# A change to a kernel

A Trainium2 kernel in raw Bass. Each change is traced through the code before it is run; then its result is given, and at the end why.

## The inputs

From the reference program:

~~~python
kernel_name = 'mk_conv_attn_hybrid_d2_conv_nchw128_4fc5e9'
~~~

The reference program's inputs, by name, type and shape:

~~~text
x: float32 [4, 128, 64, 64]
L0_conv_w1: float32 [64, 128]
L0_conv_b1: float32 [64]
L0_conv_a1: float32 []
L0_conv_w2: float32 [64, 128]
L0_conv_b2: float32 [64]
L0_conv_a2: float32 []
L0_conv_wa: float32 [128, 128]
L0_conv_ba: float32 [128]
L0_conv_aa: float32 []
L1_ffn_W: float32 [128, 128]
L1_ffn_V: float32 [128, 128]
L1_ffn_gamma: float32 [128]
L1_ffn_beta: float32 [128]
~~~

## The kernel

This version passes the check below. Parts that the changes do not touch are left out, as marked.

~~~python
import concourse.bass as bass
from concourse import mybir
from contextlib import ExitStack
from math import log
F32 = mybir.dt.float32
F16 = mybir.dt.float16
I32 = mybir.dt.int32
ACT = mybir.ActivationFunctionType
ALU = mybir.AluOpType
AX = mybir.AxisListType
def hybrid_kernel(nc, x, w1, b1, a1, w2, b2, a2, wa, ba, aa, W, V, gamma, beta, out):
    B, C, T = x.shape
    CH = w1.shape[0]
    BLK = 512
    NB = T // BLK
    NP = T // 256
    GROUP = C // 32
    HALF = BLK // 2
    LIFT = 6.0 * log(2.0)
    INV = 2.0 ** 16
    MROW = 64.0
    ROWMAX = float(C) ** 0.5
    LEN = 16
    CHUNKS = T // LEN
    WARM = 12
    COLS = B * CHUNKS
    NG = 4
    GC = COLS // NG
    CLOSE = 2.0 ** -18
    assert C == 128 and CH == 64 and T == 4096 and B == 4 and CHUNKS == COLS // NG
    with ExitStack() as ctx:
        def sb(name, shape, dt=F32):
            return ctx.enter_context(nc.sbuf_tensor(name, shape, dt))
        def signal(name):
            return ctx.enter_context(nc.semaphore(name))
        X = sb("X", [C, B * T])
        REG = sb("REG", [C, 32768])
        def f32(at, n):
            return REG[:, at:at + n]
        def f16(at, n):
            return REG[:, at:at + n // 2].bitcast(F16)
        SET = 12288
# ... lines 43 to 52 left out
        WORK = 2 * SET
# ... lines 54 to 61 left out
        WX_SLOT = [1, 3, 0, 2]
# ... lines 63 to 77 left out
        lift = sb("lift", [C, 2])
# ... lines 79 to 91 left out
        part_max = scratch[:, 3, 0:16]
# ... lines 93 to 101 left out
        y_began, z_buf = [scratch[:, 2 * j:2 * j + 2, :].rearrange("p a c -> p (a c)") for j in range(2)]
        gap = sb("gap", [C, 4])
        flag = sb("flag", [1, 1], I32)
        PS = ctx.enter_context(nc.psum_tensor("PS", [C, 8 * BLK], F32))
        def bank(j, n=1):
            return PS[:, j * BLK:(j + n) * BLK]
        o_bank, mx_bank, small_bank = bank(4), bank(5, 2), bank(7)
# ... lines 109 to 124 left out
        relu_done = signal("relu_done")
# ... lines 126 to 128 left out
        key_split = signal("key_split")
        query_split = signal("query_split")
        value_copied = signal("value_copied")
        value_split = signal("value_split")
        mx_ready = signal("mx_ready")
        mx_read = signal("mx_read")
# ... lines 135 to 142 left out
        lo_ready = signal("lo_ready")
        pv_done = signal("pv_done")
# ... lines 145 to 163 left out
        lane_done = [signal(f"lane_done{l}") for l in lanes]
# ... lines 165 to 183 left out
        def cols(b, q):
            return bass.ds(b * T + q * BLK, BLK)
        def blk(q):
            return bass.ds(q * BLK, BLK)
        wx_steps = wx.rearrange("p (n s) -> p n s", s=LEN)
        GUESS = float(0x5f3759df)
        RSQRT = 12
        STEPS = RSQRT + 2
        LAG = 2
        def jobs(m, ib):
            found = []
            if B - 1 <= m < 2 * B - 1:
                found.append((0, "tokens", m - (B - 1), ib, (m - (B - 1)) * NB + ib))
            elif m == 2 * B - 1 and not (isinstance(ib, int) and ib < LAG):
                found.append((0, "ffn", B - 1, ib - LAG, B * NB + ib - LAG))
            if m > B:
                found.append((1, "ffn", m - B - 1, ib, (m - B - 1) * NB + ib))
            return found
        LAST = [(0, B - 1, NB - 2, B * NB + NB - LAG), (1, B - 1, NB - 1, (B - 1) * NB)]
        LEAD = 24
        PAUSE = NB - 2
        def max_unit(m, ib, p):
            block, unit = (ib + 1, p + 8) if p < 8 else (ib + 2, p - 8)
            if isinstance(block, int) and block >= NB:
                m, block = m + 1, block - NB
            return (m, block, unit) if m < B else None
        def ffn_job(l, j):
            return j - B * NB if l == 0 else j
        def wx_cols(b, q):
            return bass.ds(WX_SLOT[b] * T + q * BLK, BLK)
        def after(m):
            return 6 if m < B else 7
        def before(m, ib):
            return (m, ib - 1) if not isinstance(ib, int) or ib else (m - 1, NB - 1)
        SEQ = CHUNKS - 1
        def state(s):
            if s >= WARM:
                return ys[:, s - WARM, :]
            return y_began if s == WARM - 1 else ys[:, LEN // 2 + s % 2, :]
        def last_sum(b):
            first = WX_SLOT[b] * CHUNKS
            return (X[:, b * T:(b + 1) * T].rearrange("p (k s) -> p k s", s=LEN),
                    ys[:, :, first:first + CHUNKS].rearrange("p s k -> p k s"))
        def seq_cols(buf, s, k):
            return buf[:, s, :].rearrange("p (b k) -> p b k", b=B)[:, :, bass.ds(k, 1)]
        @block.sync
        def _(sp):
# ... lines 231 to 260 left out
        W_LOADS = 16 * (8 + 3 + 3 + 3)
        @block.tensor
        def _(pe):
# ... lines 264 to 269 left out
            last.then_inc(w_turned, 1)
            nc.tensor.matmul(small_bank[:, 0:3], ones[0:1, :], a_row[0:1, 0:3], start=True, stop=True) \
                .then_inc(w_turned, 1)
            pe.wait_ge(w_ready, 1)
            pe.wait_ge(alpha_ready, 1)
            def gn_group(b):
                if b:
                    pe.wait_ge(m_ready, (b - 1) * NB + 2)
                pe.wait_ge(gn_sums, b + 1)
                nc.tensor.matmul(small_bank[:, 0:2], group_mean[:, :], gn_ms[:, :], start=True, stop=True) \
                    .then_inc(gn_mean, 1)
            def gn_biases(b):
                if b:
                    pe.wait_ge(m_ready, (b - 1) * NB + PAUSE + 1)
                pe.wait_ge(gn_scaled, b + 1)
                shift = gn_w[:, 3:4]
                nc.tensor.matmul(small_bank[:, 0:1], w1_t, shift, start=True, stop=True)
                nc.tensor.matmul(small_bank[:, 1:2], w2_t, shift, start=True, stop=True)
                nc.tensor.matmul(small_bank[0:1, 128:256], shift, wa_t, start=True, stop=True).then_inc(gn_shift, 1)
            def prepare(b):
                gn_biases(b)
                pe.wait_ge(gn_done, b + 1)
                if b:
                    done = ((b - 1) * NB + PAUSE) * 16
                    pe.wait_ge(full_ready, done + 1)
                    pe.wait_ge(mx_read, done + LEAD)
                for q in range(NB):
                    h, x_q = q % 2, X[:, b * T + q * BLK:b * T + (q + 1) * BLK]
                    pe.wait_ge(relu_done, b * NB + q)
                    nc.tensor.matmul(proj_bank[3 * h], w_s[:, 0, :], x_q, start=True, stop=True) \
                        .then_inc(proj_done, 1)
                    nc.tensor.matmul(proj_bank[3 * h + 1], w_s[:, 1, :], x_q, start=True, stop=True) \
                        .then_inc(proj_done, 1)
                    for t in range(4):
                        o = proj_bank[3 * h + 2][:, t * C:(t + 1) * C]
                        nc.tensor.matmul(o, x_q[:, t * 128:(t + 1) * 128], w_s[:, 2, :], start=True, stop=False)
                        last = nc.tensor.matmul(o, ones[0:1, :], ba_s, start=False, stop=True)
                    last.then_inc(proj_done, 1)
                pe.wait_ge(query_split, (b + 1) * NB + 2)
                pe.wait_ge(value_split, (b + 1) * NB + 2)
            def max_scores(b, ib, p):
                v = b * 128 + ib * 16 + p
                pe.wait_ge(mx_read, v)
                for t in range(2):
                    last = nc.tensor.matmul(mx_bank[:, t * BLK:(t + 1) * BLK],
                                            query_a[b % 2][:, bass.ds(ib * BLK + p // 4 * 128, 128)],
                                            key_a[b % 2][:, (p % 4 * 2 + t) * BLK:(p % 4 * 2 + t + 1) * BLK],
                                            start=True, stop=True)
                last.then_inc(mx_ready, 1)
            def turn_max(g):
                pe.wait_ge(max_found, g + 1)
                nc.tensor.transpose(small_bank[0:4, 0:128], tile_max, ident[:, :]).then_inc(max_turned, 1)
            def products(m):
                s = m % 2
                if m < B:
                    return [(key_a[s], query_a[s], C), (key_b[s], query_b[s], CH + 2)], value_hi[s], value_lo[s]
                return [(u_hi[s], u_hi[s], C), (u_hi[s], u_lo[s], C), (u_lo[s], u_hi[s], C)], t_hi[s], t_lo[s]
            def scores(m, ib, p):
                n = m * 128 + ib * 16 + p
                score_terms = products(m)[0]
                if m < B and p == 0:
                    pe.wait_ge(m_moved, 32 * (m * NB + ib + 1))
                pe.wait_ge(full_ready, n)
                for t in range(2):
                    j = 2 * p + t
                    for k, (key, query, rows) in enumerate(score_terms):
                        last = nc.tensor.matmul(bank(p % 2 * 2 + t), key[0:rows, j * 128:(j + 1) * 128],
                                                query[0:rows, blk(ib)], start=(k == 0),
                                                stop=(k == len(score_terms) - 1))
                last.then_inc(scores_ready, 1)
            def weigh(m, ib, p):
# ... lines 341 to 345 left out
                for v in (v_hi, v_lo):
                    for t in range(2):
                        j = 2 * p + t
                        nc.tensor.matmul(o_bank, v[:, j * 128:(j + 1) * 128], p_hi[p % 4][:, t * BLK:(t + 1) * BLK],
                                         start=(p == 0 and t == 0 and v is v_hi), stop=False)
                pe.wait_ge(lo_ready, n + 2)
                for t in range(2):
# ... lines 353 to 370 left out
            def turn_inverse(m, ib):
                pe.wait_ge(inv_ready, m * NB + ib + 1)
                nc.tensor.transpose(small_bank[0:4, 0:128], inv_sum, ident[:, :]).then_inc(inv_turned, 1)
            def spread_inverse(m, ib):
                pe.wait_ge(inv_split, m * NB + ib + 1)
                for t in range(4):
                    for part in (inv_hi, inv_lo):
                        last = nc.tensor.matmul(small_bank[:, t * 128:(t + 1) * 128],
                                                ident16[0:4, t:t + 1].broadcast_to([4, C]), part,
                                                start=part is inv_hi, stop=part is inv_lo)
                last.then_inc(inv_spread, 1)
            def lane_turn(l, x_q, j, staged):
                if staged:
                    pe.wait_ge(lane_staged[l], j + 1)
                pe.wait_ge(lane_stored[l], j)
                for t in range(4):
                    last = nc.tensor.transpose(bank(lane_bank[l])[:, t * 128:(t + 1) * 128],
                                               x_q[:, t * 128:(t + 1) * 128], ident[:, :])
                last.then_inc(lane_turned[l], 1)
            def lane_return(l, j):
                pe.wait_ge(lane_normed[l], j + 1)
                for t in range(4):
                    last = nc.tensor.transpose(bank(lane_bank[l])[:, t * 128:(t + 1) * 128],
                                               lane_t[l][:, t * 128:(t + 1) * 128], ident[:, :])
                last.then_inc(lane_back[l], 1)
            def lane_product(l, kind, b, q, j):
                if kind == "tokens":
                    pe.wait_ge(t_lo_ready, j + 1)
                    turned = bank(lane_bank[l]).bitcast(F16)
                    for part, src in enumerate((t_hi, t_lo)):
                        for t in range(4):
                            last = nc.tensor.transpose(turned[:, part * BLK + t * 128:part * BLK + (t + 1) * 128],
                                                       src[b % 2][:, bass.ds(q * BLK + t * 128, 128)],
                                                       ident16[:, :])
                else:
                    pe.wait_ge(lane_copied[l], ffn_job(l, j) + 1)
                    last = nc.tensor.matmul(bank(lane_bank[l]), W_t, lane_x[l], start=True, stop=True)
                last.then_inc(lane_done[l], 1)
            def attend(m, follows):
                def body(ib):
                    has_before = follows or not isinstance(ib, int) or ib > 0
                    resumes = m + 1 < B and isinstance(ib, int) and ib == PAUSE
                    pm, pb = before(m, ib)
                    nb = m * NB + ib
                    chained = m < B - 1 or m == B - 1 and not (isinstance(ib, int) and ib == NB - 1)
                    others = []
                    if m < B - 1 and not (isinstance(ib, int) and ib == 0):
                        others.append((gn_scaled, m + 2))
                    for l, kind, b, q, j in jobs(m, ib):
                        if l == 0:
                            others.append((lane_normed[l], j + 1))
                    for p in range(NP):
                        scores(m, ib, p)
                        unit = max_unit(m, ib, p)
                        if unit:
                            max_scores(*unit)
                        if p >= 2:
                            weigh(m, ib, p - 2)
                        elif has_before and not resumes:
                            weigh(pm, pb, NP + p - 2)
                        if has_before:
                            if p == after(m):
                                column_sums(pm, pb, others)
                            if p == after(m) + 2 and pm < B:
                                turn_inverse(pm, pb)
                            if p == after(m) + 4 and pm < B:
                                spread_inverse(pm, pb)
                        norms_next = m + 1 < B and isinstance(ib, int) and ib == 0
                        if p == 12 and chained:
                            pe.wait_ge(o_normed, nb + 1)
                            turn_max(nb + 1)
                        for l, kind, b, q, j in jobs(m, ib):
                            if p == 2 + 6 * l:
                                lane_turn(l, lane_x[l], j, True)
                            if p == 13 and kind == "ffn":
                                if l == 0:
                                    pe.wait_ge(o_normed, nb + 1)
                                lane_return(l, j)
                            if p == 15:
                                if kind == "tokens":
                                    pe.wait_ge(o_normed, nb + 1)
                                    if chained:
                                        pe.wait_ge(m_ready, nb + 2)
                                lane_product(l, kind, b, q, j)
                        if p == NP - 1 and norms_next:
                            gn_group(m + 1)
                body(0)
                if m < B:
                    with pe.Fori(1, PAUSE) as ib:
                        body(ib)
                    if m + 1 < B:
                        weigh(m, PAUSE - 1, NP - 2)
                        weigh(m, PAUSE - 1, NP - 1)
                        prepare(m + 1)
                    body(PAUSE)
                    body(PAUSE + 1)
                else:
                    first = LAG if m == 2 * B - 1 else 1
                    for ib in range(1, first):
                        body(ib)
                    with pe.Fori(first, NB) as ib:
                        body(ib)
            def finish(m):
                weigh(m, NB - 1, NP - 2)
                weigh(m, NB - 1, NP - 1)
                column_sums(m, NB - 1, [(lane_stored[0], B * NB + NB - LAG)])
            gn_group(0)
            prepare(0)
            for v in range(LEAD):
                max_scores(0, v // 16, v % 16)
                if v == 17:
                    turn_max(0)
            for m in range(2 * B):
                if m >= B:
                    pe.wait_ge(lane_stored[0], (m - B + 1) * NB)
                attend(m, follows=m > 0)
            finish(2 * B - 1)
            pe.wait_ge(x_updated, 2 * B * NB)
            for l, b, q, j in LAST:
                lane_turn(l, X[:, b * T + q * BLK:b * T + (q + 1) * BLK], j, False)
            for l, b, q, j in LAST:
                lane_return(l, j)
            for l, b, q, j in LAST:
                lane_product(l, "ffn", b, q, j)
            pe.wait_ge(bn_ready, 1)
            for s in range(1, WARM + LEN):
                for g in range(NG):
                    gs = slice(g * GC, (g + 1) * GC)
                    prev = state(s - 1)[:, gs]
                    pe.wait_ge(y_ready[g], s)
                    if s == WARM:
                        pe.wait_ge(start_set, 1)
                    nc.tensor.matmul(bank(g)[:, 0:GC], V_t, prev, start=True, stop=True) \
                        .then_inc(vy_ready[g], 1)
            pe.wait_ge(gap_ready, 1)
            nc.tensor.transpose(small_bank[0:1, 0:128], gap[:, 0:1], ident[:, :]).then_inc(gap_max, 1)
            pe.wait_ge(flag_ready, 1)
            far = pe.value_load(flag[0:1, 0:1], min_val=0, max_val=1)
            DONE = WARM + LEN
            with pe.If(far > 0):
                with pe.Fori(0, SEQ) as k:
                    for s in range(LEN):
                        prev = seq_cols(ys, (s - 1) % LEN, k + (1 if s else 0))
                        pe.wait_ge(y_ready[0], DONE + k * LEN + s)
                        nc.tensor.matmul(bank(0)[:, 0:B], V_t, prev, start=True, stop=True) \
                            .then_inc(vy_ready[0], 1)
        @block.scalar
        def _(act):
            act.sem_inc(relu_done, 1)
            act.sem_inc(full_ready, 1)
            act.wait_ge(w_turned, 1)
# ... lines 522 to 526 left out
            def prepare(b):
                s = b % 2
                act.wait_ge(gn_done, b + 1)
                if b:
                    done = ((b - 1) * NB + PAUSE) * 16
                    act.wait_ge(pv_done, done + 3)
                    act.wait_ge(lo_ready, done + 1)
                    act.wait_ge(sum_added, done + 1)
                else:
                    act.wait_ge(alpha_ready, 1)
                def copy_query(q, h):
                    act.wait_ge(act_done, b * NB + q + 2)
                    nc.scalar.activation(query_a[s][:, blk(q)], pos[h][0], ACT.Copy).then_inc(query_copied, 1)
                def pair(i):
                    for h in range(2):
                        q = 2 * i + h
                        n = b * NB + q
                        src = proj_bank[3 * h:3 * h + 3]
                        act.wait_ge(query_split, n + 1)
                        act.wait_ge(value_split, n + 1)
                        for j in range(3):
                            act.wait_ge(proj_done, 3 * n + j + 2)
                            nc.scalar.activation(pos[h][j], src[j], ACT.Relu, bias=bias_s[:, j:j + 1] if j < 2 else 0.0)
                        if not isinstance(q, int) or q:
                            copy_query(q - 1, 1 - h)
                        act.wait_ge(act_done, n + 1)
                        for j in range(3):
                            last = nc.scalar.activation(neg[j], src[j], ACT.Relu, scale=-1.0,
                                                        bias=bias_s[:, 2 + j:3 + j] if j < 2 else 0.0)
                        last.then_inc(relu_done, 1)
                pair(0)
                with act.Fori(1, NB // 2) as i:
                    pair(i)
                copy_query(NB - 1, 1)
            def lane_stage(l, kind, b, q, j):
                act.wait_ge(x_updated, ((B if kind == "ffn" else 0) + b) * NB + q + 1)
                act.wait_ge(lane_done[l], j)
                nc.scalar.activation(lane_x[l], X[:, cols(b, q)], ACT.Copy).then_inc(lane_staged[l], 1)
            def lane_hi(l, b, q, j):
                act.wait_ge(lane_normed[l], j + 1)
                nc.scalar.activation(t_hi[b % 2][:, blk(q)], lane_t[l], ACT.Copy).then_inc(t_hi_ready, 1)
            def lane_copy(l, j):
                act.wait_ge(lane_back[l], ffn_job(l, j) + 1)
                nc.scalar.activation(lane_x[l], bank(lane_bank[l]), ACT.Copy).then_inc(lane_copied[l], 1)
            def lane_store(l, kind, b, q, j):
                act.wait_ge(lane_done[l], j + 1)
                if kind == "tokens":
                    turned = bank(lane_bank[l]).bitcast(F16)
                    nc.scalar.activation(u_hi[b % 2][:, blk(q)], turned[:, 0:BLK], ACT.Copy)
                    last = nc.scalar.activation(u_lo[b % 2][:, blk(q)], turned[:, BLK:2 * BLK], ACT.Copy)
                else:
                    last = nc.scalar.activation(wx[:, wx_cols(b, q)], bank(lane_bank[l]), ACT.Copy)
                last.then_inc(lane_stored[l], 1)
            def copy_out(m, ib):
                nb = m * NB + ib
                act.wait_ge(pv_done, (nb + 1) * 16 + 3)
                act.wait_ge(o_normed, nb + 1)
                nc.scalar.activation(o_copy, o_bank, ACT.Copy).then_inc(o_copied, 1)
            def attend(m, follows):
                scale = 1.0 if m < B else C ** -0.5
                bias = lift[:, 0:1] if m < B else lift[:, 1:2]
                def body(ib):
                    has_before = follows or not isinstance(ib, int) or ib > 0
                    for p in range(NP):
                        n = m * 128 + ib * 16 + p
                        src = bank(p % 2 * 2, 2)
                        act.wait_ge(scores_ready, n + 1)
                        act.wait_ge(pv_done, n)
                        nc.scalar.activation(p_hi[p % 4], src, ACT.Exp, bias=bias, scale=scale) \
                            .then_inc(hi_ready, 1)
                        act.wait_ge(lo_ready, n)
                        act.wait_ge(sum_added, n)
                        nc.scalar.activation(p_full[p % 2], src, ACT.Exp, bias=bias, scale=scale) \
                            .then_inc(full_ready, 1)
                        if p == 1 and has_before:
                            copy_out(*before(m, ib))
                        for l, kind, b, q, j in jobs(m, ib):
                            if p == 5 * l:
                                lane_stage(l, kind, b, q, j)
                            if p == 7 and kind == "tokens":
                                lane_hi(l, b, q, j)
                            if p == 13 and kind == "ffn":
                                lane_copy(l, j)
                            if p == 15:
                                lane_store(l, kind, b, q, j)
                body(0)
                if m < B:
                    with act.Fori(1, PAUSE) as ib:
                        body(ib)
                    if m + 1 < B:
                        prepare(m + 1)
                    body(PAUSE)
                    body(PAUSE + 1)
                else:
                    first = LAG if m == 2 * B - 1 else 1
                    for ib in range(1, first):
                        body(ib)
                    with act.Fori(first, NB) as ib:
                        body(ib)
            prepare(0)
            for m in range(2 * B):
                attend(m, follows=m > 0)
            copy_out(2 * B - 1, NB - 1)
            for l, b, q, j in LAST:
                lane_copy(l, j)
            for l, b, q, j in LAST:
                lane_store(l, "ffn", b, q, j)
            act.wait_ge(bn_ready, 1)
            shift = bn_mv[:, 5:6]
            for s in range(WARM + LEN):
                for g in range(NG):
                    gs = slice(g * GC, (g + 1) * GC)
                    dst = state(s)[:, gs]
                    act.wait_ge(z_ready[g], s + 1)
                    nc.scalar.activation(dst, z_buf[:, gs], ACT.Sigmoid, bias=shift).then_inc(y_ready[g], 1)
            act.wait_ge(flag_ready, 1)
            far = act.value_load(flag[0:1, 0:1], min_val=0, max_val=1)
            DONE = WARM + LEN
            with act.If(far > 0):
                with act.Fori(0, SEQ) as k:
                    for s in range(LEN):
                        act.wait_ge(z_ready[0], DONE + k * LEN + s + 1)
                        nc.scalar.activation(seq_cols(ys, s, k + 1), z_buf[:, 0:B].rearrange("p (b o) -> p b o", o=1),
                                             ACT.Sigmoid, bias=shift).then_inc(y_ready[0], 1)
        @block.vector
        def _(dve):
            dve.sem_inc(lo_ready, 1)
            dve.sem_inc(o_normed, 1)
            dve.sem_inc(query_split, 2)
            dve.sem_inc(act_done, 1)
            dve.sem_inc(key_split, 1)
            steps = [0]
            def link(ins):
                ins.then_inc(dve_step, 1)
                steps[0] += 1
                dve.wait_ge(dve_step, steps[0])
            def rsqrt(src, v, y, w, after_each, guess=True, rounds=3):
                if guess:
                    after_each(nc.vector.tensor_scalar(v, src, 1e-5, None, ALU.add))
                    after_each(nc.vector.tensor_scalar(w.bitcast(I32), v.bitcast(I32), 1, None,
                                                       ALU.logical_shift_right))
                    after_each(nc.vector.tensor_scalar(y.bitcast(I32), w.bitcast(I32), -1.0, GUESS,
                                                       ALU.mult, ALU.add))
                for _ in range(rounds):
                    after_each(nc.vector.tensor_tensor(w, y, y, ALU.mult))
                    after_each(nc.vector.scalar_tensor_tensor(out=w, in0=w, scalar=-0.5, in1=v, op0=ALU.mult,
                                                              op1=ALU.mult))
                    after_each(nc.vector.scalar_tensor_tensor(out=y, in0=w, scalar=1.5, in1=y, op0=ALU.add,
                                                              op1=ALU.mult))
            def gn_count(b, q):
                nc.vector.bn_stats(gn_st[:, q, :], X[:, b * T + q * BLK:b * T + (q + 1) * BLK]).then_inc(gn_counted, 1)
            def gn_channels(b):
                dve.wait_ge(gn_counted, (b + 1) * NB)
                link(nc.vector.bn_aggr(gn_mv[:, :], gn_st[:, :, :].rearrange("p q s -> p (q s)")))
                mean, var = gn_mv[:, 0:1], gn_mv[:, 1:2]
                nc.vector.tensor_copy(gn_ms[:, 0:1], mean)
                link(nc.vector.tensor_tensor(gn_w[:, 2:3], mean, mean, ALU.mult))
                nc.vector.tensor_tensor(gn_ms[:, 1:2], var, gn_w[:, 2:3], ALU.add).then_inc(gn_sums, 1)
            def gn_scale(b):
                dve.wait_ge(gn_mean, b + 1)
                link(nc.vector.tensor_copy(gn_ms[:, :], small_bank[:, 0:2]))
                link(nc.vector.tensor_tensor(gn_w[:, 2:3], gn_ms[:, 0:1], gn_ms[:, 0:1], ALU.mult))
                link(nc.vector.tensor_tensor(gn_w[:, 0:1], gn_ms[:, 1:2], gn_w[:, 2:3], ALU.subtract))
                rsqrt(gn_w[:, 0:1], gn_w[:, 0:1], gn_w[:, 1:2], gn_w[:, 2:3], link)
                nc.vector.tensor_scalar(w_s[:, :, :].rearrange("p j c -> p (j c)"),
                                        w_t[:, 0:3, :].rearrange("p j c -> p (j c)"), gn_w[:, 1:2], None, ALU.mult)
                nc.vector.scalar_tensor_tensor(out=gn_w[:, 3:4], in0=gn_ms[:, 0:1], scalar=-1.0, in1=gn_w[:, 1:2],
                                               op0=ALU.mult, op1=ALU.mult).then_inc(gn_scaled, 1)
            def gn_bias(b):
                dve.wait_ge(gn_shift, b + 1)
                link(nc.vector.tensor_tensor(bias_s[:, 0:2], bias12[:, :], small_bank[:, 0:2], ALU.add))
                nc.vector.tensor_scalar(bias_s[:, 2:4], bias_s[:, 0:2], -1.0, None, ALU.mult)
                nc.vector.tensor_tensor(ba_s, ba_row[0:1, :], small_bank[0:1, 128:256], ALU.add) \
                    .then_inc(gn_done, 1)
            def prepare(b):
                s = b % 2
                gn_bias(b)
                if b:
                    done = ((b - 1) * NB + PAUSE) * 16
                    dve.wait_ge(sum_added, done + 1)
                    dve.wait_ge(lo_ready, done + 1)
                def split_query(q, h):
                    dve.wait_ge(query_copied, b * NB + q + 1)
                    nc.vector.tensor_tensor(query_b[s][0:CH, blk(q)], pos[h][0][0:CH, :], query_a[s][0:CH, blk(q)],
                                            ALU.subtract).then_inc(query_split, 1)
                def pair(i):
                    for h in range(2):
                        q = 2 * i + h
                        n = b * NB + q
                        if not isinstance(q, int) or q:
                            split_query(q - 1, 1 - h)
                        dve.wait_ge(relu_done, n + 2)
                        for j in range(3):
                            last = nc.vector.scalar_tensor_tensor(out=pos[h][j], in0=neg[j], scalar=neg_a[:, j:j + 1],
                                                                  in1=pos[h][j], op0=ALU.mult, op1=ALU.add)
                        last.then_inc(act_done, 1)
                        dve.wait_ge(act_done, n + 2)
                        dve.wait_ge(key_split, n + 1)
                        key = pos[h][1]
                        nc.vector.tensor_copy(key_a[s][0:CH, blk(q)], key[0:CH, :])
                        nc.vector.tensor_copy(hi_tmp[CH:C, :], key[CH:C, :]).then_inc(key_copied, 1)
                        dve.wait_ge(key_copied, n + 1)
                        nc.vector.tensor_tensor(key_a[s][CH:C, blk(q)], key[CH:C, :], hi_tmp[CH:C, :], ALU.subtract) \
                            .then_inc(key_split, 1)
                pair(0)
                with dve.Fori(1, NB // 2) as i:
                    pair(i)
                split_query(NB - 1, 1)
            def reduce_max(b, ib, p):
                v = b * 128 + ib * 16 + p
                if p == 0:
                    dve.wait_ge(max_found, b * NB + ib)
                dve.wait_ge(mx_ready, v + 1)
                nc.vector.reduce_max(part_max[:, p:p + 1], mx_bank, AX.X).then_inc(mx_read, 1)
            def find_max(g):
                dve.wait_ge(mx_read, (g + 1) * 16)
                dve.wait_ge(max_turned, g)
                nc.vector.tensor_reduce(tile_max, part_max.rearrange("p (t k) -> p t k", k=4),
                                        AX.X, ALU.max).then_inc(max_found, 1)
            def split_max(g):
                dve.wait_ge(max_turned, g + 1)
                dve.wait_ge(m_moved, 32 * g)
                turned = small_bank[0:4, 0:128]
                nc.vector.tensor_scalar(m_hi, turned, -1.0 / MROW, None, ALU.mult).then_inc(m_hi_made, 1)
                dve.wait_ge(m_hi_made, g + 1)
                nc.vector.scalar_tensor_tensor(out=m_lo, in0=turned, scalar=-1.0 / MROW, in1=m_hi,
                                               op0=ALU.mult, op1=ALU.subtract).then_inc(m_ready, 1)
            dve.wait_ge(x_loaded[0], 16)
            for q in range(NB):
# ... lines 756 to 760 left out
            def invert(m, ib):
                dve.wait_ge(sums_ready, m * NB + ib + 1)
                nc.vector.reciprocal(inv_sum, small_bank[:, 0:4]).then_inc(inv_ready, 1)
            def split_inverse(m, ib):
                nb = m * NB + ib
                turned = small_bank[0:4, 0:128]
                dve.wait_ge(inv_turned, nb + 1)
                nc.vector.tensor_scalar(inv_hi, turned, INV, None, ALU.mult).then_inc(inv_hi_made, 1)
                dve.wait_ge(inv_hi_made, nb + 1)
                nc.vector.scalar_tensor_tensor(out=inv_lo, in0=turned, scalar=INV, in1=inv_hi,
                                               op0=ALU.mult, op1=ALU.subtract).then_inc(inv_split, 1)
            def normalise(m, ib):
                nb = m * NB + ib
                dve.wait_ge(inv_spread, nb + 1)
                dve.wait_ge(o_copied, nb + 1)
                dve.wait_ge(x_updated, nb)
                nc.vector.scalar_tensor_tensor(out=o_norm, in0=small_bank, scalar=1.0 / INV, in1=o_copy,
                                               op0=ALU.mult, op1=ALU.mult).then_inc(o_normed, 1)
            def invert_half(m, ib, half):
                nb = m * NB + ib
                hs = slice(half * HALF, (half + 1) * HALF)
                dve.wait_ge(sums_ready, nb + 1)
                dve.wait_ge(x_updated, nb)
                nc.vector.reciprocal(o_norm[:, hs], small_bank[:, hs]).then_inc(inv_made, 1)
            def weight(m, ib):
                nb = m * NB + ib
                dve.wait_ge(inv_made, 2 * (nb - B * NB) + 2)
                dve.wait_ge(o_copied, nb + 1)
                nc.vector.tensor_tensor(o_norm, o_norm, o_copy, ALU.mult).then_inc(o_normed, 1)
# ... lines 790 to 800 left out
            def lane_rsqrt(l, j, part):
                done = [2 + 6 * part]
                def after_each(ins):
                    ins.then_inc(lane_step[l], 1)
                    done[0] += 1
                    dve.wait_ge(lane_step[l], j * STEPS + done[0])
                mine = slice(4 * l, 4 * l + 4)
                rsqrt(lane_mv[:, mine, 1], lane_w[:, 0, mine], lane_w[:, 1, mine], lane_w[:, 2, mine], after_each,
                      guess=part == 0, rounds=1 + part)
                assert done[0] == (8, STEPS)[part]
            def lane_norm(l, j):
                for t in range(4):
                    ts, k = slice(t * 128, (t + 1) * 128), 4 * l + t
                    last = nc.vector.tensor_scalar(lane_t[l][:, ts], bank(lane_bank[l])[:, ts], lane_mv[:, k, 0:1],
                                                   lane_w[:, 1, k:k + 1], ALU.subtract, ALU.mult)
                last.then_inc(lane_normed[l], 1)
            def lane_lo(l, b, q, j):
                dve.wait_ge(t_hi_ready, j + 1)
                nc.vector.tensor_tensor(t_lo[b % 2][:, blk(q)], lane_t[l], t_hi[b % 2][:, blk(q)], ALU.subtract) \
                    .then_inc(t_lo_ready, 1)
            def lane_count(l, b, q, j):
                dve.wait_ge(lane_stored[l], j + 1)
                nc.vector.bn_stats(bn_st[:, bass.ds(b * NB + q, 1), :], wx[:, wx_cols(b, q)]).then_inc(wx_counted, 1)
            def attend(m, follows):
                def body(ib):
                    has_before = follows or not isinstance(ib, int) or ib > 0
                    chained = m < B - 1 or m == B - 1 and not (isinstance(ib, int) and ib == NB - 1)
                    norms_next = m + 1 < B and isinstance(ib, int) and ib == 0
                    for p in range(NP):
                        n = m * 128 + ib * 16 + p
                        unit = max_unit(m, ib, p)
                        if unit:
                            reduce_max(*unit)
                        if p == 7 and chained:
                            find_max(m * NB + ib + 1)
                        dve.wait_ge(full_ready, n + 2)
                        dve.wait_ge(pv_done, n + 2)
                        nc.vector.tensor_tensor(p_lo[p % 2], p_full[p % 2], p_hi[p % 4], ALU.subtract) \
                            .then_inc(lo_ready, 1)
                        if has_before:
                            pm, pb = before(m, ib)
                            if pm < B:
                                if p == after(m):
                                    invert(pm, pb)
                                if p == after(m) + 2:
                                    split_inverse(pm, pb)
                                if p == after(m) + 4:
                                    normalise(pm, pb)
                            else:
                                if p in (after(m), after(m) + 1):
                                    invert_half(pm, pb, p - after(m))
                                if p == after(m) + 2:
                                    weight(pm, pb)
                        for l, kind, b, q, j in jobs(m, ib):
                            if p == 2 + 6 * l:
                                lane_stats(l, j, j * STEPS)
                            if p == 3 + 6 * l:
                                lane_rsqrt(l, j, 0)
                            if p == 4 + 6 * l:
                                lane_rsqrt(l, j, 1)
                            if p == 5 + 6 * l:
                                lane_norm(l, j)
                            if p == 9 and kind == "tokens":
                                lane_lo(l, b, q, j)
                            if p == 15 and kind == "ffn":
                                lane_count(l, b, q, j)
                        if p == 13 and chained:
                            split_max(m * NB + ib + 1)
                        if norms_next:
                            if p == 2:
                                dve.wait_ge(x_loaded[m + 1], 16)
                            if 2 <= p < 2 + NB:
                                gn_count(m + 1, p - 2)
                            if p == 14:
                                gn_channels(m + 1)
                            if p == NP - 1:
                                gn_scale(m + 1)
                body(0)
                if m < B:
                    with dve.Fori(1, PAUSE) as ib:
                        body(ib)
                    if m + 1 < B:
                        prepare(m + 1)
                    body(PAUSE)
                    body(PAUSE + 1)
                else:
                    first = LAG if m == 2 * B - 1 else 1
                    for ib in range(1, first):
                        body(ib)
                    with dve.Fori(first, NB) as ib:
                        body(ib)
            def finish(m):
                invert_half(m, NB - 1, 0)
                invert_half(m, NB - 1, 1)
                weight(m, NB - 1)
            prepare(0)
            for v in range(LEAD):
                if v == 16:
                    find_max(0)
                reduce_max(0, v // 16, v % 16)
                if v == 17:
                    split_max(0)
            for m in range(2 * B):
                attend(m, follows=m > 0)
            finish(2 * B - 1)
            for l, b, q, j in LAST:
                lane_stats(l, j, j * STEPS)
            link(nc.vector.tensor_copy(lane_w[:, 0, :], lane_mv[:, :, 1]))
            rsqrt(lane_w[:, 0, :], lane_w[:, 0, :], lane_w[:, 1, :], lane_w[:, 2, :], link)
            for l, b, q, j in LAST:
                lane_norm(l, j)
            for l, b, q, j in LAST:
                lane_count(l, b, q, j)
            dve.wait_ge(wx_counted, B * NB)
            link(nc.vector.bn_aggr(bn_mv[:, 0:2], bn_st[:, :, :].rearrange("p j s -> p (j s)")))
            rsqrt(bn_mv[:, 1:2], bn_mv[:, 7:8], bn_mv[:, 3:4], bn_mv[:, 8:9], link)
            link(nc.vector.tensor_tensor(bn_mv[:, 4:5], bn_mv[:, 3:4], gb[:, 0:1], ALU.mult))
            link(nc.vector.tensor_tensor(bn_mv[:, 6:7], bn_mv[:, 0:1], bn_mv[:, 4:5], ALU.mult))
            nc.vector.tensor_tensor(bn_mv[:, 5:6], gb[:, 1:2], bn_mv[:, 6:7], ALU.subtract).then_inc(bn_ready, 1)
            dve.wait_ge(bn_ready, 1)
            gain = bn_mv[:, 4:5]
            def batch_cols(g, s):
                if s >= WARM:
                    return wx_steps[:, g * GC:(g + 1) * GC, s - WARM], 0
                return wx_steps[:, g * GC:(g + 1) * GC - 1, LEN - WARM + s], 1
            for s in range(WARM + LEN):
                for g in range(NG):
                    src, skip = batch_cols(g, s)
                    z = z_buf[:, g * GC + skip:(g + 1) * GC]
                    if s == 0:
                        if g == 0:
                            link(nc.vector.memset(z_buf, 0.0))
                        nc.vector.tensor_scalar(z, src, gain, None, ALU.mult).then_inc(z_ready[g], 1)
                    else:
                        dve.wait_ge(vy_ready[g], s)
                        nc.vector.scalar_tensor_tensor(out=z, in0=src, scalar=gain,
                                                       in1=bank(g)[:, skip:GC], op0=ALU.mult,
                                                       op1=ALU.add).then_inc(z_ready[g], 1)
                if s == WARM - 1:
                    for g in range(NG):
                        dve.wait_ge(y_ready[g], WARM)
                    nc.vector.memset(y_began.rearrange("p (b k) -> p b k", b=B)[:, :, 0:1], 0.0) \
                        .then_inc(start_set, 1)
            for g in range(NG):
                dve.wait_ge(y_ready[g], WARM + LEN)
            dve.wait_ge(start_set, 1)
            began = y_began.rearrange("p (b k) -> p b k", b=B)[:, :, 1:CHUNKS]
            ended = ys[:, LEN - 1, :].rearrange("p (b k) -> p b k", b=B)[:, :, 0:CHUNKS - 1]
            diff = z_buf[:, 0:B * (CHUNKS - 1)].rearrange("p (b k) -> p b k", b=B)
            link(nc.vector.tensor_tensor(diff, began, ended, ALU.subtract))
            link(nc.vector.tensor_tensor(diff, diff, diff, ALU.mult))
            link(nc.vector.tensor_scalar(diff, diff, CLOSE * CLOSE, None, ALU.is_le))
            nc.vector.tensor_reduce(gap[:, 0:1], diff, AX.XY, ALU.min).then_inc(gap_ready, 1)
            dve.wait_ge(gap_max, 1)
            link(nc.vector.tensor_reduce(gap[0:1, 1:2], small_bank[0:1, 0:128], AX.X, ALU.min))
            nc.vector.tensor_scalar(flag[0:1, 0:1], gap[0:1, 1:2], -1.0, 1.0, ALU.mult, ALU.add) \
                .then_inc(flag_ready, 1)
            dve.wait_ge(flag_ready, 1)
            far = dve.value_load(flag[0:1, 0:1], min_val=0, max_val=1)
            DONE = WARM + LEN
            with dve.If(far > 0):
                with dve.Fori(0, SEQ) as k:
                    for s in range(LEN):
                        dve.wait_ge(vy_ready[0], DONE - 1 + k * LEN + s + 1)
                        src = wx_steps[:, :, s].rearrange("p (b k) -> p b k", b=B)[:, :, bass.ds(k + 1, 1)]
                        nc.vector.scalar_tensor_tensor(
                            out=z_buf[:, 0:B].rearrange("p (b o) -> p b o", o=1), in0=src, scalar=gain,
                            in1=bank(0)[:, 0:B].rearrange("p (b o) -> p b o", o=1),
                            op0=ALU.mult, op1=ALU.add).then_inc(z_ready[0], 1)
                dve.wait_ge(y_ready[0], DONE + SEQ * LEN)
# ... lines 971 to 975 left out
        def _(pool):
            pool.sem_inc(sum_added, 1)
            pool.sem_inc(value_split, 2)
            made = [0]
            def link(ins):
                ins.then_inc(pool_step, 1)
                made[0] += 1
                pool.wait_ge(pool_step, made[0])
# ... lines 984 to 999 left out
            def zeros(rows, n):
                return zero[0:rows, 0:1].broadcast_to([rows, n])
            def prepare(b):
                s = b % 2
                with pool.Fori(0, NB // 2) as i:
                    for h in range(2):
                        n = b * NB + 2 * i + h
                        q = blk(2 * i + h)
                        pool.wait_ge(act_done, n + 2)
                        nc.gpsimd.tensor_tensor(value_hi[s][:, q], pos[h][2], zeros(C, BLK), ALU.add) \
                            .then_inc(value_copied, 1)
                        nc.gpsimd.tensor_tensor(key_b[s][0:CH, q], pos[h][1][0:CH, :], zeros(CH, BLK), ALU.add)
                        pool.wait_ge(value_copied, n + 1)
                        nc.gpsimd.tensor_tensor(value_lo[s][:, q], pos[h][2], value_hi[s][:, q], ALU.subtract) \
                            .then_inc(value_split, 1)
            def update(m, ib):
                nb = m * NB + ib
                pool.wait_ge(o_normed, nb + 2)
                x_b = X[:, cols(m % B, ib)]
                nc.gpsimd.tensor_tensor(x_b, x_b, o_norm, ALU.add).then_inc(x_updated, 1)
            def attend(m, follows):
                def body(ib):
                    has_before = follows or not isinstance(ib, int) or ib > 0
                    for p in range(NP):
                        nb = m * NB + ib
                        n = nb * 16 + p
                        full = p_full[p % 2]
                        pool.wait_ge(full_ready, n + 2)
                        pool.wait_ge(sum_added, n + 1)
                        if p == 0:
                            pool.wait_ge(sums_folded, nb)
                        if p == 0:
                            last = nc.gpsimd.tensor_tensor(sum_run, full, zeros(C, 1024), ALU.add)
                        else:
                            last = nc.gpsimd.tensor_tensor(sum_run, sum_run, full, ALU.add)
                        last.then_inc(sum_added, 1)
                        if p == NP - 1:
                            pool.wait_ge(sum_added, n + 2)
                            pool.wait_ge(sums_ready, nb)
                            nc.gpsimd.tensor_tensor(sum_end, sum_run[:, 0:BLK], sum_run[:, BLK:2 * BLK], ALU.add) \
                                .then_inc(sums_folded, 1)
                        if p == after(m) + 5 and has_before:
                            update(*before(m, ib))
# ... lines 1043 to 1060 left out
_INS = ['x', 'L0_conv_w1', 'L0_conv_b1', 'L0_conv_a1', 'L0_conv_w2', 'L0_conv_b2', 'L0_conv_a2', 'L0_conv_wa',
        'L0_conv_ba', 'L0_conv_aa', 'L1_ffn_W', 'L1_ffn_V', 'L1_ffn_gamma', 'L1_ffn_beta']
def kernel(**inputs):
# ... lines 1064 to 1071 left out
    for name in _INS:
# ... lines 1073 to 1078 left out
        args.append(nc.dram_tensor(f"in_{name}", a.shape, _mybir.dt.from_np(a.dtype), kind="ExternalInput").ap())
    args.append(nc.dram_tensor("out_0", (n, c, h * w), _mybir.dt.float32, kind="ExternalOutput").ap())
# ... lines 1081 to 1084 left out
~~~

## The check

Each version is built for the chip and then run in the instruction-level simulator with its race detector on. The run must end, and the outputs must be finite and agree with the reference within bounds. A version can fail by a data race, a semaphore race, a deadlock, NaN or inf, wrong values, a read of memory that it has not written, or a refusal by the build. The simulator fills memory that was never written with NaN and refuses most reads of bytes that still belong to an earlier tile.

## Change 1, to the kernel above

~~~diff
--- before.py
+++ after.py
@@ -202,6 +202,8 @@
         LAST = [(0, B - 1, NB - 2, B * NB + NB - LAG), (1, B - 1, NB - 1, (B - 1) * NB)]
         LEAD = 24
         PAUSE = NB - 2
+        def lead_bank(v):
+            return (mx_bank, bank(0, 2), bank(2, 2))[v % 3]
         def max_unit(m, ib, p):
             block, unit = (ib + 1, p + 8) if p < 8 else (ib + 2, p - 8)
             if isinstance(block, int) and block >= NB:
@@ -305,13 +307,17 @@
                         nc.tensor.matmul(o, x_q[:, t * 128:(t + 1) * 128], w_s[:, 2, :], start=True, stop=False)
                         last = nc.tensor.matmul(o, ones[0:1, :], ba_s, start=False, stop=True)
                     last.then_inc(proj_done, 1)
-                pe.wait_ge(query_split, (b + 1) * NB + 2)
-                pe.wait_ge(value_split, (b + 1) * NB + 2)
-            def max_scores(b, ib, p):
+                if b:
+                    pe.wait_ge(relu_done, (b + 1) * NB)
+                else:
+                    pe.wait_ge(query_split, NB + 2)
+            def max_scores(b, ib, p, held=1):
                 v = b * 128 + ib * 16 + p
-                pe.wait_ge(mx_read, v)
+                dst = mx_bank if held == 1 else lead_bank(v)
+                if held == 1 or v >= held:
+                    pe.wait_ge(mx_read, v - held + 1)
                 for t in range(2):
-                    last = nc.tensor.matmul(mx_bank[:, t * BLK:(t + 1) * BLK],
+                    last = nc.tensor.matmul(dst[:, t * BLK:(t + 1) * BLK],
                                             query_a[b % 2][:, bass.ds(ib * BLK + p // 4 * 128, 128)],
                                             key_a[b % 2][:, (p % 4 * 2 + t) * BLK:(p % 4 * 2 + t + 1) * BLK],
                                             start=True, stop=True)
@@ -421,6 +427,11 @@
                             others.append((lane_normed[l], j + 1))
                     for p in range(NP):
                         scores(m, ib, p)
+                        if resumes and p == 0:
+                            pe.wait_ge(relu_done, (m + 2) * NB + 1)
+                        if resumes and p == 8:
+                            pe.wait_ge(query_split, (m + 2) * NB + 2)
+                            pe.wait_ge(value_split, (m + 2) * NB + 2)
                         unit = max_unit(m, ib, p)
                         if unit:
                             max_scores(*unit)
@@ -477,9 +488,11 @@
             gn_group(0)
             prepare(0)
             for v in range(LEAD):
-                max_scores(0, v // 16, v % 16)
+                max_scores(0, v // 16, v % 16, held=3)
                 if v == 17:
                     turn_max(0)
+            pe.wait_ge(mx_read, LEAD)
+            pe.wait_ge(value_split, NB + 2)
             for m in range(2 * B):
                 if m >= B:
                     pe.wait_ge(lane_stored[0], (m - B + 1) * NB)
@@ -587,13 +600,19 @@
                 bias = lift[:, 0:1] if m < B else lift[:, 1:2]
                 def body(ib):
                     has_before = follows or not isinstance(ib, int) or ib > 0
+                    resumes = m + 1 < B and isinstance(ib, int) and ib == PAUSE
                     for p in range(NP):
                         n = m * 128 + ib * 16 + p
                         src = bank(p % 2 * 2, 2)
+                        if resumes and p in (0, 3):
+                            act.wait_ge(query_split, (m + 2) * NB + 1 + p // 3)
+                            act.wait_ge(value_split, (m + 2) * NB + 1 + p // 3)
                         act.wait_ge(scores_ready, n + 1)
                         act.wait_ge(pv_done, n)
                         nc.scalar.activation(p_hi[p % 4], src, ACT.Exp, bias=bias, scale=scale) \
                             .then_inc(hi_ready, 1)
+                        if resumes and p == 1:
+                            act.wait_ge(key_split, (m + 2) * NB + 1)
                         act.wait_ge(lo_ready, n)
                         act.wait_ge(sum_added, n)
                         nc.scalar.activation(p_full[p % 2], src, ACT.Exp, bias=bias, scale=scale) \
@@ -631,6 +650,7 @@
                 lane_copy(l, j)
             for l, b, q, j in LAST:
                 lane_store(l, "ffn", b, q, j)
+            nc.scalar.activation(gap[:, 2:3], lift[:, 0:1], ACT.Sigmoid)
             act.wait_ge(bn_ready, 1)
             shift = bn_mv[:, 5:6]
             for s in range(WARM + LEN):
@@ -732,12 +752,12 @@
                 with dve.Fori(1, NB // 2) as i:
                     pair(i)
                 split_query(NB - 1, 1)
-            def reduce_max(b, ib, p):
+            def reduce_max(b, ib, p, src=mx_bank):
                 v = b * 128 + ib * 16 + p
                 if p == 0:
                     dve.wait_ge(max_found, b * NB + ib)
                 dve.wait_ge(mx_ready, v + 1)
-                nc.vector.reduce_max(part_max[:, p:p + 1], mx_bank, AX.X).then_inc(mx_read, 1)
+                nc.vector.reduce_max(part_max[:, p:p + 1], src, AX.X).then_inc(mx_read, 1)
             def find_max(g):
                 dve.wait_ge(mx_read, (g + 1) * 16)
                 dve.wait_ge(max_turned, g)
@@ -833,6 +853,8 @@
                             reduce_max(*unit)
                         if p == 7 and chained:
                             find_max(m * NB + ib + 1)
+                        if m + 1 < B and isinstance(ib, int) and ib == PAUSE and p == 0:
+                            dve.wait_ge(value_split, (m + 2) * NB + 2)
                         dve.wait_ge(full_ready, n + 2)
                         dve.wait_ge(pv_done, n + 2)
                         nc.vector.tensor_tensor(p_lo[p % 2], p_full[p % 2], p_hi[p % 4], ALU.subtract) \
@@ -897,7 +919,7 @@
             for v in range(LEAD):
                 if v == 16:
                     find_max(0)
-                reduce_max(0, v // 16, v % 16)
+                reduce_max(0, v // 16, v % 16, lead_bank(v))
                 if v == 17:
                     split_max(0)
             for m in range(2 * B):
@@ -909,6 +931,9 @@
             rsqrt(lane_w[:, 0, :], lane_w[:, 0, :], lane_w[:, 1, :], lane_w[:, 2, :], link)
             for l, b, q, j in LAST:
                 lane_norm(l, j)
+            for l, b, q, j in LAST:
+                dve.wait_ge(lane_done[l], j + 1)
+            link(nc.vector.memset(z_buf, 0.0))
             for l, b, q, j in LAST:
                 lane_count(l, b, q, j)
             dve.wait_ge(wx_counted, B * NB)
@@ -928,8 +953,6 @@
                     src, skip = batch_cols(g, s)
                     z = z_buf[:, g * GC + skip:(g + 1) * GC]
                     if s == 0:
-                        if g == 0:
-                            link(nc.vector.memset(z_buf, 0.0))
                         nc.vector.tensor_scalar(z, src, gain, None, ALU.mult).then_inc(z_ready[g], 1)
                     else:
                         dve.wait_ge(vy_ready[g], s)
~~~

### Trace

1. The hunks, in order.
 - `lead_bank(v)` is new: it cycles `mx_bank` (banks 5, 6), banks 0-1 and banks 2-3.
 - PE `prepare` loses its closing waits on `query_split` and `value_split`. It now waits `relu_done >= (b+1)*NB` for b > 0, or `query_split >= NB+2` for b = 0.
 - `max_scores` gains `held`, which alters its destination and its `mx_read` wait.
 - PE `attend` at block PAUSE waits `relu_done` at p 0, and `query_split` and `value_split` at p 8.
 - The PE lead loop uses `held=3`, then waits `mx_read >= 24` and `value_split >= NB+2`.
 - ACT at block PAUSE waits `query_split`/`value_split` at p 0 and 3, and `key_split` in the middle of p 1.
 - ACT runs one Sigmoid into `gap[:, 2:3]`.
 - DVE `reduce_max` takes a source and the lead loop passes `lead_bank(v)`. DVE waits `value_split` at PAUSE p 0.
 - The memset of `z_buf` moves before the last `lane_count`, behind `lane_done` waits.

2. Lead banks: can PE overwrite a pair before DVE has read it? Units 0, 1, 2 go to banks 5-6, 0-1, 2-3 with no `mx_read` wait. Unit 3 goes to 5-6 and waits `mx_read >= 3-3+1 = 1`, so unit 0 has been read. Unit 4 waits 2 (unit 1 used 0-1). Unit 17 waits 15, so units 0-14 are read, and 14 was the last on pair 2. Unit 23 waits 21, so unit 20 is read. DVE calls `reduce_max(..., lead_bank(v))` with the same v, after `mx_ready >= v+1`. The names and counts agree, and PE and DVE are on different banks whenever they overlap.

3. Entry to the lead: are banks 0-3, 5 and 6 free of projections at b = 0? `query_split` starts at 2, so NB+2 = 10 means all eight splits. The eighth waits the eighth `query_copied`. ACT issues that copy behind `act_done` for q = 7, which DVE gives only after `relu_done` for q = 7. All ACT reads of `proj_bank` precede that increment. `key_a` is finished too: DVE issues `key_split` for q = 7 before `split_query(NB - 1, 1)`, and the Trainium skill's PSUM page calls the VectorE queue strict FIFO. The banks are free.

4. `scores(0, 0, 0)` writes banks 0-1 waiting only `m_moved >= 32` and `full_ready >= 0`, and p = 1 writes 2-3 with `full_ready >= 1`, which the initial `act.sem_inc(full_ready, 1)` meets. None of these waits protects lead units 22 (banks 0-1) and 23 (banks 2-3). The new `pe.wait_ge(mx_read, LEAD)` does. Unit 24 next uses banks 5-6 with `mx_read >= 24`. `key_b`, `value_hi` and `value_lo` come from Pool; `value_split` starts at 2, so NB+2 covers all eight. ACT's first `p_hi` write waits `scores_ready`, so it follows both query and value completion through PE.

5. Lead deadlock? DVE at v = 16 runs `find_max(0)` (needs 16 reads), then `reduce_max` 16 and 17, then `split_max(0)`, which waits `max_turned >= 1`. PE issues units 16 and 17 (needing 14 and 15 reads), then `turn_max(0)` waiting `max_found >= 1`. DVE reaches 16 reads from units 0-15 alone, so both proceed. The `part_max` slots reused by v = 16 on are held by `max_found`. No cycle.

6. Resume at PAUSE, PE side. Take m = 0, b = 1: `relu_done` starts at 1, so `>= 16` means 15 blocks are done, through q = 6 of batch 1. Block q = 7 may still be read from `proj_bank[3:6]`. Does `scores(0, 6, 0)` on banks 0-1 hit it? The definition of `proj_bank` is left out. The six projection banks are waited on through `full_ready` and `mx_read`, which fits 0-3 plus 5-6; a list in that order puts h = 1 on 3, 5, 6. At p 0, after `scores`, PE waits `relu_done >= 17`, everything, before `max_scores` touches 5-6 and before p = 1 touches 2-3. The printed waits fit such a list; the list itself cannot be confirmed.

7. PE operands there. At p < 8 `max_unit` gives block 7 of batch 0, the old set. At p = 8 it gives batch 1, block 0, reading `key_a[1]` and `query_a[1]`. The new wait `query_split >= 2*8+2 = 18` stands before `unit` in the same trip, so all eight splits of batch 1 are in. `value_split >= 18` also stands there, before any use of set 1 by `attend(1)`.

8. ACT, DVE and Pool at PAUSE: the work buffers `pos`, `neg` and `hi_tmp` share space with `p_*` at offsets left out. ACT at p 0 waits 17 on both splits, so q = 6 (`pos[0]`) is finished by DVE and Pool; Pool's `key_b` read of `pos[0][1]` precedes its `value_split` on that queue. At p 3 it waits 18, so `pos[1]` is finished. Between `p_hi[1]` and `p_full[1]` it waits `key_split >= 17`; that count starts at 1, so all sixteen are done, which releases `hi_tmp`. DVE's `p_lo` waits `value_split >= 18`, after its own splits.

9. Is `neg` exposed? DVE's reads of `neg` for q = 7 come after `split_query(6)`, so the p 0 wait does not cover them; `p_hi[0]`, `p_full[0]` and `p_hi[1]` are written before the `key_split` wait. This matters only if `neg` lies on those tiles. `neg` may lie in scratch: `part_max` sits in `scratch[:, 3, 0:16]`, and the lanes are idle while m < B-1. That is a reading of the layout, not a printed line, so some risk remains. `sum_run` cannot share with `pos` or `neg`: the old ACT `prepare` never waited for the fold that reads it.

10. Resume deadlock? ACT's waits need DVE and Pool inside `prepare`, which need only ACT's finished relus and copies. DVE's p 0 `reduce_max` needs PE's unit, which needs `relu_done` 17, already issued by ACT. DVE's `value_split` wait needs Pool, which needs `act_done`. All of these advance.

11. The `gap[:, 2:3]` Sigmoid: `gap` is [C, 4], and later printed accesses use columns 0 and 1. `lift` was read as a bias by every earlier Exp. `[128, 1]` SBUF to SBUF is legal on ScalarE. Nothing reads column 2.

12. The moved memset: `z_buf` covers scratch slots 2-3, which may hold lane buffers. For LAST, j = 38 on lane 0: 32 tokens plus 6 ffn jobs are earlier, so `lane_done >= 39` is the final product. Lane 1 has 24 earlier jobs, so 25 is final. PE does both `lane_return`s before the products, and matmuls complete in program order, so PE reads of `lane_t` and `lane_x` are over; ACT's `lane_copy` writes precede the products through `lane_copied`. The `part_max` use ended long before. The `link` waits for the memset, so the s = 0 writes of z follow it, and the skipped columns are still zero. `lane_normed` is given before the new waits, so PE can reach them.

13. Weighing: no printed line yields a fault. The riskiest new accesses are the early `p_hi[0]`, `p_full[0]` and `p_hi[1]` writes while q = 7 is still being prepared; the staged `query_split`, `value_split` and `key_split` waits release the buffers in a consistent order, with the hidden offsets as the residual doubt. The lead's bank reuse is closed by `pe.wait_ge(mx_read, v - held + 1)` and `pe.wait_ge(mx_read, LEAD)`. The forecast is a pass, with a data race at the resume as the alternative.

Verdict before the run: it passes the check (chance of passing: 85 in 100).

### Result

The version failed with a data race.

~~~text
RaceCondition: Single-core race (core 0)
WRITE(REG) without proper synchronization with prior op READ(REG) which is DVE instruction #432, but this WRITE is only synchronized with DVE instructions through #431.
Prior Instruction I-13737 : DVE TensorTensor out=[dt.float16@REG_set:R[DVE_tmp_13742][[65536, 64], [1, 512]]] in=[dt.float32@REG_set+2123776:[[32768, 64], [1, 512]], dt.float16@REG_set+4252672:[[65536, 64], [1, 512]]] op=AluOpType.subtract  update:S[key_split]++1
Current Instruction I-13753 : DVE TensorTensor wait:S[pv_done]>=98 out=[dt.float16@REG_set+53248:[[65536, 128], [1, 1024]]] in=[dt.float32@REG_set+27648:[[32768, 128], [1, 1024]], dt.float16@REG_set+49152:[[65536, 128], [1, 1024]]] op=AluOpType.subtract  update:S[lo_ready]++1
~~~

## Trying a fix

The current instruction is DVE's `p_lo` subtraction for n = 96 (m = 0, block 6, p = 0): it waits `pv_done` >= n + 2 = 98. The prior one is the `key_split` subtraction, #432. Its key input starts at float32 column 2123776 - 64 * 32768 = 26624; `p_lo` starts at float16 column 53248, the same bytes, likely `pos[1][1]` of q = 7. DVE queue order proves no completion. ACT's p 0 wait, `query_split` >= 17, ends with q = 6, issued before #432, and `value_split` >= 18 counts Pool's work. PE's closing `query_split` wait, moved to p 8 by the change, used to cover #432 through `scores_ready` and `full_ready`. DVE must wait for `key_split` itself before `p_lo` at PAUSE; putting the wait there keeps PE's and ACT's early start.

~~~diff
--- before.py
+++ after.py
@@ -856,4 +856,5 @@
                         if m + 1 < B and isinstance(ib, int) and ib == PAUSE and p == 0:
                             dve.wait_ge(value_split, (m + 2) * NB + 2)
+                            dve.wait_ge(key_split, (m + 2) * NB + 1)
                         dve.wait_ge(full_ready, n + 2)
                         dve.wait_ge(pv_done, n + 2)
~~~

`key_split` starts at 1 and gains 8 per prepared batch, so 17, 25 and 33 at m = 0, 1, 2 count every key subtraction, #432 included. All are issued before the wait, so no deadlock arises. ACT's `copy_query(7)` waits `act_done` for q = 7, so its own early writes cannot overtake the reads of `neg`. The remaining risk is a hidden overlap: the left-out `proj_bank` list, or the scratch slots under the moved memset. Chance of passing: 86 in 100.

The patched version passed the check.

The run confirms that `key_split` closes the reported race and that no second fault shows; the patched version was not run on a chip. For the check the patch cures the fault. DVE now holds its first `p_lo` at PAUSE until its own key subtractions are complete, and every early start of the change stays. The key is `pos[1][1]` by the printed lines: DVE's `key_split` wait at each q counts every earlier key subtraction, so only that of q = 7, where h = 1, can be left unordered. The doubts about `proj_bank` and scratch rest on left-out lines.

## Why change 1 failed

The deciding rule is the checker's: program order on DVE alone does not count as synchronization, so a wait or an explicit drain has to cover the earlier read. Before the change PE's closing `query_split` wait did so, because `split_query(NB - 1, 1)` stands behind the subtract on DVE. The Trainium skill's PSUM page calls VectorE's queue strict FIFO, and its VectorE page measured one intervening op removing a read-after-write hazard. Here a split and a `reduce_max` intervene before a write after a read.

On a chip. Only the checker objects to this; by the code and the pages no harm to the result on a chip follows (not run).

The trace in hindsight. Step 8 went wrong: "DVE's `p_lo` waits `value_split >= 18`, after its own splits." It took issue order on DVE for completion, and a Pool semaphore for one that covers a DVE read. Pool can reach 18 once `act_done` is 17, which DVE raises before it issues the q = 7 key subtract. Following each wait at n = 96 would have shown that none covers that subtract: ACT's `key_split >= 17` stands at p 1, after the `full_ready` that DVE needs.

The offsets are left out, but the new `value_split` wait in front of `p_lo` already suggests that `p_lo` reuses preparation buffers. `dve.wait_ge(key_copied, n + 1)` shows the kernel ordering DVE against itself by semaphore.

Step 9 asked the right question only of ACT's writes and of `neg`. Its doubt about `neg` was needless wherever `neg` lies: ACT's `copy_query(NB - 1, 1)` in `prepare(1)` waits `act_done >= 17`, which DVE raises with its last read of `neg`. Step 13 then ranked ACT's writes as the riskiest and passed over the DVE write. The semaphore counts of steps 6 and 8 hold.

To carry over. When a change delays a wait on another engine, list every access that the old wait ordered, including the overwriting engine's own earlier reads, and find for each a wait, before the first overwrite, that covers it, through its own increment or that of a later compute instruction on the same engine (or, for the overwriting engine's own accesses, an explicit drain). For this checker, DVE program order is not such a wait.
